# A change to a kernel

A Trainium2 kernel in Tile. Each change is traced through the code before it is run; then its result is given, and at the end why.

## The inputs

From the reference program:

~~~python
kernel_name = 'mk_prb_d2_jaxref_r8_5d6802'
~~~

The reference program's inputs, by name, type and shape:

~~~text
L0_attn_x: float32 [2, 512, 256]
L0_attn_rope_cache: float32 [512, 128]
L0_attn_position_ids: int32 [1, 512]
L0_attn_W_qkvz: float32 [256, 12288]
L0_attn_W_ba: float32 [256, 64]
L0_attn_conv_w: float32 [8192, 4]
L0_attn_dt_bias: float32 [32]
L0_attn_A_log: float32 [32]
L0_attn_norm_w: float32 [128]
L0_attn_W_out: float32 [4096, 256]
L0_ffn_w_gate_up: float32 [2048, 256]
L0_ffn_w_proj: float32 [256, 1024]
L1_attn_w_q: float32 [256, 256]
L1_attn_w_k: float32 [256, 64]
L1_attn_w_v: float32 [256, 64]
L1_attn_w_o: float32 [256, 256]
L1_attn_attn_norm_w: float32 [256]
L1_attn_moe_norm_w: float32 [256]
L1_attn_gate_w: float32 [256, 8]
L1_attn_w1: float32 [8, 256, 128]
L1_attn_w3: float32 [8, 256, 128]
L1_attn_w2: float32 [8, 128, 256]
L1_ffn_w1: float32 [1024, 256]
L1_ffn_b1: float32 [1024]
L1_ffn_w2: float32 [256, 1024]
L1_ffn_b2: float32 [256]
~~~

## The kernel

This version passes the check below. Parts that the changes do not touch are left out, as marked.

~~~python
import math
from contextlib import ExitStack, nullcontext
import numpy as np
import concourse.bass as bass
import concourse.tile as tile
from concourse import mybir
from concourse._compat import with_exitstack
F32 = mybir.dt.float32
F32R = mybir.dt.float32r
BF16 = mybir.dt.bfloat16
AF = mybir.ActivationFunctionType
ALU = mybir.AluOpType
AX = mybir.AxisListType
PSUM = bass.MemoryType.PSUM
DRAM = bass.MemoryType.DRAM
P = 128
D = 256
KD = D // P
B = 2
T = 512
N = B * T
HK = 16
HV = 32
NC = T // P
FF0 = 1024
FF1 = 1024
NH = 16
HD = 16
NE = 8
# ... lines 30 to 32 left out
def mm_group(nc, out, pairs):
    last = len(pairs) - 1
    for n, (lhsT, rhs) in enumerate(pairs):
        nc.tensor.matmul(out, lhsT, rhs, start=n == 0, stop=n == last)
def split(nc, hi, lo, src, hi_engine=None, lo_engine=None):
    if hi_engine is None or hi_engine is nc.scalar:
        nc.scalar.copy(hi, src)
    else:
        hi_engine.tensor_copy(hi, src)
    (lo_engine or nc.gpsimd).tensor_tensor(lo, src, hi.bitcast(F32), ALU.subtract)
def mm_split(nc, out, pairs, start=True, stop=True):
    steps = []
    for (ah, al), (bh, bl) in pairs:
        if bl is not None:
            steps.append((ah, bl))
        steps.append((ah, bh))
        if al is not None:
            steps.append((al, bh))
    last = len(steps) - 1
    for n, (lhsT, rhs) in enumerate(steps):
        nc.tensor.matmul(out, lhsT, rhs, start=start and n == 0, stop=stop and n == last)
def rsqrt(g, y, x):
    g.nc.gpsimd.tensor_tensor(y, x, g.half.to_broadcast(list(x.shape)), ALU.pow)
def token_layernorm(g, dst, src):
    nc = g.nc
    nt = src.shape[1]
    st = g.tmp.tile([P, nt, 6], F32, tag="bnst", name="bnst")
    mv = g.tmp.tile([P, nt, 2], F32, tag="bnmv", name="bnmv")
# ... lines 61 to 63 left out
    r = g.tmp.tile([P, nt], F32, tag="bnr", name="bnr")
# ... lines 65 to 68 left out
    return mv[:, :, 1], r
def channels(g, src, outs, tag="tr", seqs=range(B)):
    nc = g.nc
    for b in seqs:
        for k in range(KD):
            ps = g.psum(tag)
            for c in range(NC):
                nc.tensor.transpose(ps[:, c * P : (c + 1) * P], src[:, b * NC + c, k * P : (k + 1) * P], g.ident)
            outs(k, slice(b * T, (b + 1) * T), ps)
def ternary_groups(g, pool, wT, raw, width, kt):
    nc = g.nc
    for k in range(kt):
        for c0 in range(0, width, T):
            w = min(T, width - c0)
            c = slice(c0, c0 + w)
            def t(name):
                return pool.tile([P, T], BF16, tag=name, name=name)[:, :w]
# ... lines 86 to 98 left out
def ffn0(g, acc, xh, xl, w_gu, w_proj):
    nc, tc = g.nc, g.tc
    nf = FF0 // P
    with tc.tile_pool(name="f0w", bufs=1) as wp, tc.tile_pool(name="f0t", bufs=2) as tp:
        gu_raw = wp.tile([P, KD, 2 * FF0], F32, tag="gu_raw", name="gu_raw")
        pr_raw = wp.tile([P, nf, D], F32, tag="pr_raw", name="pr_raw")
        block = wp.tile([P, P], F32, tag="block", name="block")
        nc.sync.dma_start(out=block, in_=g.block)
        g.block64 = wp.tile([P, P], BF16, tag="blk", name="blk")
# ... lines 108 to 111 left out
        guT = wp.tile([P, KD, 2 * FF0], F32R, tag="guT", name="guT")
        prT = wp.tile([P, nf, D], F32R, tag="prT", name="prT")
        ternary_groups(g, tp, guT, gu_raw, 2 * FF0, KD)
        ternary_groups(g, tp, prT, pr_raw, D, nf)
        for b in range(B):
            t = slice(b * T, (b + 1) * T)
            hh = tp.tile([P, nf, T], F32R, tag="f0h", name="f0h", bufs=1)
            hl = tp.tile([P, nf, T], F32R, tag="f0l", name="f0l", bufs=1)
            tot = g.psum("lv")[0:1, :]
            for f in range(nf):
# ... lines 122 to 125 left out
                h = tp.tile([P, T], F32, tag="f0s", name="f0s")
                nc.scalar.activation(h, pg, AF.Silu)
                nc.vector.tensor_tensor(h, pu, h, ALU.mult)
                split(nc, hh[:, f, :], hl[:, f, :], h)
                sq = tp.tile([P, T], F32, tag="f0q", name="f0q")
                nc.scalar.activation(sq, h, AF.Square)
                nc.tensor.matmul(tot, g.ones[:, 0:1], sq, start=f == 0, stop=f == nf - 1)
            r = tp.tile([1, T], F32, tag="f0r", name="f0r")
# ... lines 134 to 137 left out
            rc = tp.tile([P, NC], F32, tag="f0c", name="f0c")
# ... lines 139 to 146 left out
def gates(g, pool, xh, xl, w_ba, dt_bias, a_log):
    nc, tc = g.nc, g.tc
    nt = B * NC
    def keep(name):
        return pool.tile([P, nt, HV], F32, tag=name, name=name)
    beta, ngc, neg, kd, el = keep("beta"), keep("ngc"), keep("neg"), keep("kd"), keep("el")
    rows = g.dram.tile([B, 2, HV, T], F32, tag="rows", name="rows")
    with tc.tile_pool(name="gt", bufs=1) as tp:
        def t(name):
            return tp.tile([P, nt, HV], F32, tag=name, name=name)
        wba = tp.tile([P, KD, 2 * HV], F32, tag="wba", name="wba")
        nc.sync.dma_start(out=wba, in_=w_ba.rearrange("(k p) n -> p k n", p=P))
        wh = tp.tile([P, KD, 2 * HV], F32R, tag="wbah", name="wbah")
        wl = tp.tile([P, KD, 2 * HV], F32R, tag="wbal", name="wbal")
        split(nc, wh, wl, wba, lo_engine=nc.vector)
        dtb = tp.tile([P, HV], F32, tag="dtb", name="dtb")
        nc.sync.dma_start(out=dtb, in_=dt_bias.partition_broadcast(P))
        na = tp.tile([P, HV], F32, tag="na", name="na")
# ... lines 165 to 173 left out
        upper = tp.tile([P, P], F32, tag="upper", name="upper")
        after = tp.tile([P, P], F32, tag="after", name="after")
        nc.sync.dma_start(out=upper, in_=g.upper)
        nc.sync.dma_start(out=after, in_=g.after)
        def heads(x):
            return x.rearrange("p t (g r) -> p t g r", r=2)
        nc.scalar.activation(heads(beta), bav[:, :, :, 0:2], AF.Exp, scale=-1.0)
        nc.vector.tensor_scalar(beta, beta, 1.0, None, op0=ALU.add)
        nc.vector.reciprocal(beta, beta)
        nc.vector.tensor_tensor(heads(lg), bav[:, :, :, 2:4], dtb.rearrange("p (g r) -> p g r", r=2).unsqueeze(1).to_broadcast([P, nt, HK, 2]), ALU.add)
        nc.vector.tensor_scalar(e, lg, -1.0, None, op0=ALU.mult)
        nc.vector.tensor_tensor(e, e, lg, ALU.min)
# ... lines 186 to 200 left out
        for b in range(B):
            for w, src in ((0, gc), (1, eg)):
                hc = tp.tile([P, HV, NC], F32, tag="hc", name="hc", bufs=2)
# ... lines 204 to 206 left out
                hr = tp.tile([P, P], F32, tag="hr", name="hr", bufs=2)
# ... lines 208 to 210 left out
def delta_rule(g, acc, xh, xl, w_qkvz, w_ba, conv_w, dt_bias, a_log, norm_w, w_out):
    nc, tc = g.nc, g.tc
    U = 2 * NC
    with ExitStack() as st:
        def pool(name, bufs):
            return st.enter_context(tc.tile_pool(name=name, bufs=bufs))
        wp, cp = pool("gw", 1), pool("gc", 1)
        beta, ngc, neg, kd, el, rows = gates(g, cp, xh, xl, w_ba, dt_bias, a_log)
        yp, up = pool("gy", 2), pool("gu", 1)
        conv = cp.tile([P, 64, 4], F32, tag="conv", name="conv")
        nc.sync.dma_start(out=conv, in_=conv_w)
        normw = cp.tile([P, 1], F32, tag="normw", name="normw")
# ... lines 223 to 225 left out
        for n in range(nxt):
            x = cp.tile([P, U, P], F32, tag=f"xt{n}", name=f"xt{n}")
            nc.gpsimd.memset(x, 0.0)
            xts.append(x)
        for n in range(2):
            x = cp.tile([P, U, 64], F32, tag=f"xb{n}", name=f"xb{n}")
            nc.gpsimd.memset(x, 0.0)
            xbs.append(x)
        last = []
        def table(out, in_, func, **kw):
            with ExitStack() as after:
                while last:
                    after.enter_context(tc.issue_after(last.pop()))
                last.append(nc.scalar.activation(out, in_, func, **kw).ins)
        ws = {}
        def load(name, c0, width, bufs):
            hi = wp.tile([P, KD, width], F32R, tag=f"{name}h", name=f"{name}h", bufs=bufs)
            lo = wp.tile([P, KD, width], F32R, tag=f"{name}l", name=f"{name}l", bufs=bufs)
            for c in range(0, width, 2 * P):
                raw = wp.tile([P, KD, 2 * P], F32, tag="raw", name="raw", bufs=2)
                nc.sync.dma_start(out=raw, in_=w_qkvz[:, c0 + c : c0 + c + 2 * P].rearrange("(k p) n -> p k n", p=P))
                split(nc, hi[:, :, c : c + 2 * P], lo[:, :, c : c + 2 * P], raw)
            ws[name] = hi, lo
        def convolved(name, group, b, dst):
            s = slice(b * T + group % 4 * P, b * T + (group % 4 + 1) * P)
            wh, wl = ws[name]
            ps = g.psum("mm")
            mm_split(nc, ps, [((xh[:, k, s], xl[:, k, s]), (wh[:, k, :], wl[:, k, :])) for k in range(KD)])
            tap = conv[:, group, :]
            nc.scalar.activation(dst, ps, AF.Identity, scale=tap[:, 3:4])
            for j in (1, 2, 3):
                nc.vector.scalar_tensor_tensor(dst[:, j:], ps[:, : T - j], tap[:, 3 - j : 4 - j], dst[:, j:], op0=ALU.mult, op1=ALU.add)
        class Seq:
            pass
        class Unit:
            pass
        def chunk_rows(src):
            ps = g.psum("tr").rearrange("p (c d) -> p c d", c=NC)
            for c in range(NC):
                nc.tensor.transpose(ps[:, c, :], src[:, c * P : (c + 1) * P], g.ident)
            return ps
        def squares(dst, ps):
            for c in range(NC):
                nc.scalar.activation(ps[:, c, :], ps[:, c, :], AF.Square, accum_out=dst[:, c : c + 1])
        def keys_pre(h):
            seqs = []
            for b in range(B):
                s = Seq()
                s.b, s.h = b, h
                s.k = yp.tile([P, T], F32, tag="k", name="k", bufs=8)
                convolved("wk", HK + h, b, s.k)
                seqs.append(s)
            return seqs
        def weights(h):
            if h + 1 < HK and (h + 1) % 4 == 0:
                load("wk", (HK // 4 + (h + 1) // 4) * 6 * P, T, 1)
            if h % 4 == 0:
                load("wq", h // 4 * 6 * P, T, 1)
            if h % 2 == 0:
                load("wv", (HK // 2 + h // 2) * 6 * P, T, 1)
            load("wz", h * 6 * P + T, 2 * P, 1)
        def keys_norm(h, seqs):
            for s in seqs:
                ps = chunk_rows(s.k)
                s.rows = yp.tile([P, NC, P], F32, tag="krows", name="krows", bufs=6)
                nc.scalar.copy(s.rows, ps)
                s.ss = up.tile([P, NC], F32, tag="kss", name="kss", bufs=4)
                squares(s.ss, ps)
        def keys_decay(h, seqs):
            for s in seqs:
                b = s.b
                cols = slice(b * NC, (b + 1) * NC)
                rk = up.tile([P, NC], F32, tag="rk", name="rk", bufs=2)
                r2 = up.tile([P, NC], F32, tag="r2", name="r2", bufs=2)
                s.rinv = up.tile([P, NC], F32, tag="rinv", name="rinv", bufs=4)
                nc.vector.tensor_scalar(s.ss, s.ss, 1e-6, None, op0=ALU.add)
                rsqrt(g, rk, s.ss)
                nc.vector.tensor_tensor(s.rinv, s.ss, rk, ALU.mult)
                nc.vector.tensor_tensor(r2, rk, rk, ALU.mult)
                s.c = up.tile([P, NC, 2], F32, tag="cc", name="cc", bufs=4)
                s.nc = up.tile([P, NC, 2], F32, tag="ncc", name="ncc", bufs=4)
                s.ckd = up.tile([P, NC, 2], F32, tag="ckd", name="ckd", bufs=4)
                vh = slice(2 * h, 2 * h + 2)
                nc.vector.tensor_tensor(s.c, beta[:, cols, vh], r2.unsqueeze(2).to_broadcast([P, NC, 2]), ALU.mult)
                nc.vector.tensor_scalar(s.nc, s.c, -1.0, None, op0=ALU.mult)
                nc.vector.tensor_tensor(s.ckd, s.c, kd[:, cols, vh], ALU.mult)
                s.units = []
                for r in range(2):
                    u = Unit()
                    u.s, u.r, u.vh = s, r, 2 * h + r
                    u.e = up.tile([P, NC, P], F32, tag="e", name="e", bufs=8)
                    nc.sync.dma_start(out=u.e.rearrange("p c i -> p (c i)"), in_=rows[b, 0, u.vh, :].partition_broadcast(P))
                    nc.gpsimd.affine_select(out=u.e, in_=u.e, pattern=[[0, NC], [1, P]], compare_op=ALU.is_ge, fill=-1e30, base=0, channel_multiplier=-1)
                    for c in range(NC):
                        table(u.e[:, c, :], u.e[:, c, :], AF.Exp, bias=ngc[:, b * NC + c, u.vh : u.vh + 1])
                    s.units.append(u)
                ps = g.psum("mm").rearrange("p (c i) -> p c i", c=NC)
                for c in range(NC):
                    kc = s.k[:, c * P : (c + 1) * P]
                    nc.tensor.matmul(ps[:, c, :], kc, kc, start=True, stop=True)
                s.nt = up.tile([P, U, P], F32, tag="nt", name="nt", bufs=2)
                for u in s.units:
                    for c in range(NC):
                        nc.scalar.activation(s.nt[:, u.r * NC + c, :], ps[:, c, :], AF.Identity, scale=s.nc[:, c, u.r : u.r + 1])
                    n = s.nt[:, u.r * NC : (u.r + 1) * NC, :]
                    nc.gpsimd.tensor_tensor(n, n, u.e, ALU.mult)
        def base_load(seqs):
            scr = g.dram.tile([B, U, 4, 32, 32], F32, tag="scr1", name="scr1", bufs=2)
            for s in seqs:
                for m in range(4):
                    d = slice(32 * m, 32 * m + 32)
                    nc.sync.dma_start(out=scr[s.b, :, m].rearrange("u j i -> j u i"), in_=s.nt[d, :, d])
            nb = up.tile([P, 32, 32], F32, tag="nb", name="nb", bufs=1)
            nc.sync.dma_start(out=nb.rearrange("p j i -> p (j i)"), in_=scr.rearrange("b u m j i -> (b u m) (j i)").unsqueeze(0).to_broadcast([2, 64, 1024]))
            return nb
        def base(nb, n):
            xc = up.tile([P, 16, 32], F32, tag="xc", name="xc", bufs=1)
            nc.sync.dma_start(out=xc.rearrange("p q i -> p (q i)"), in_=g.eyes)
            tmp = up.tile([P, 16, 32], F32, tag="xtmp", name="xtmp", bufs=1)
            eng = nc.gpsimd
            for j in range(31):
                nq, ni = j // 2 + 1, 31 - j
                t = tmp[:, :nq, :ni]
                eng.tensor_tensor(t, xc[:, :nq, j : j + 1].to_broadcast([P, nq, ni]), nb[:, j : j + 1, j + 1 :].to_broadcast([P, nq, ni]), ALU.mult)
                eng.tensor_tensor(xc[:, :nq, j + 1 :], xc[:, :nq, j + 1 :], t, ALU.add)
            scr = g.dram.tile([B, U, 4, 16, 2, 32], F32, tag="scr2", name="scr2", bufs=2)
            for two in range(2):
                nc.sync.dma_start(out=scr[:, :, :, :, two].rearrange("b u m q i -> (b u m) q i"), in_=xc[64 * two : 64 * two + 64])
            return scr
        def inverse(h, seqs, scr):
            for s in seqs:
                xt = xts[(2 * h + s.b) % nxt]
                x = xbs[s.b]
                for m in range(4):
                    d = slice(32 * m, 32 * m + 32)
                    nc.sync.dma_start(out=xt[d, :, d], in_=scr[s.b, :, m].rearrange("u q two i -> (q two) u i"))
                for m in range(3):
                    d = slice(32 * m, 32 * m + 32)
                    f = slice(32 * (m % 2), 32 * (m % 2) + 32)
                    nc.vector.transpose(x[d, :, f], xt[d, :, d])
                s.xt, s.x = xt, x
            for s in seqs:
                xt, x, nt = s.xt, s.x, s.nt
                s.a = up.tile([P, U, 32], F32, tag="a32", name="a32", bufs=2)
                s.ps = g.psum("lv").rearrange("p (w u i) -> p w u i", w=2, u=U)
                for d in (0, 64):
                    for u in range(U):
                        nc.tensor.matmul(s.ps[d + 32 : d + 64, 0, u, :], nt[d : d + 32, u, d + 32 : d + 64], x[d : d + 32, u, 0:32], start=True, stop=True)
                nc.scalar.copy(s.a[32:64], s.ps[32:64, 0])
                nc.vector.tensor_copy(s.a[96:128], s.ps[96:128, 0])
            for s in seqs:
                xt, x, a = s.xt, s.x, s.a
                for u in range(U):
                    nc.tensor.matmul(s.ps[32:64, 1, u, :], xt[32:64, u, 32:64], a[32:64, u, :], start=True, stop=True)
                for d in (0, 64):
                    for u in range(U):
                        nc.tensor.matmul(s.ps[d : d + 32, 1, u, :], a[d + 32 : d + 64, u, :], xt[d + 32 : d + 64, u, d + 32 : d + 64], start=True, stop=True)
                nc.vector.tensor_copy(x[32:64, :, 0:32], s.ps[32:64, 1])
                nc.scalar.copy(xt[0:32, :, 32:64], s.ps[0:32, 1])
                nc.scalar.copy(xt[64:96, :, 96:128], s.ps[64:96, 1])
            for s in seqs:
                s.a = up.tile([P, U, 64], F32, tag="a64", name="a64", bufs=2)
                s.ps = g.psum("lv").rearrange("p (u i) -> p u i", u=U)
                for u in range(U):
                    nc.tensor.matmul(s.ps[64:128, u, :], s.nt[0:64, u, 64:128], s.x[0:64, u, :], start=True, stop=True)
                nc.scalar.copy(s.a[64:128], s.ps[64:128])
            for s in seqs:
                for u in range(U):
                    nc.tensor.matmul(s.ps[0:64, u, :], s.a[64:128, u, :], s.xt[64:128, u, 64:128], start=True, stop=True)
                nc.vector.tensor_copy(s.xt[0:64, :, 64:128], s.ps[0:64])
        def queries(h, s):
            ps = g.psum("mm").rearrange("p (c i) -> p c i", c=NC)
            for c in range(NC):
                d = slice(c * P, (c + 1) * P)
                nc.tensor.matmul(ps[:, c, :], s.k[:, d], s.q[:, d], start=True, stop=True)
            for u in s.units:
                nc.vector.tensor_tensor(u.e, u.e, ps, ALU.mult)
            ps = chunk_rows(s.q)
            s.qs = up.tile([P, NC], F32, tag="qss", name="qss", bufs=4)
            squares(s.qs, ps)
        def values(u):
            ps = chunk_rows(u.v)
            u.vb = up.tile([P, NC, P], F32, tag="vb", name="vb", bufs=4)
            nc.vector.tensor_tensor(u.vb, ps, u.s.rinv.unsqueeze(2).to_broadcast([P, NC, P]), ALU.mult)
        def scan(s, c):
            t8 = s.b * NC + c
            d = slice(c * P, (c + 1) * P)
            def t2(name, bufs):
                return up.tile([P, 2, P], F32, tag=name, name=name, bufs=bufs)
            def ps4():
                return g.psum("sc").rearrange("p (w r i) -> p w r i", w=2, r=2)
            ps = ps4()
            if c:
                nc.tensor.matmul(ps[:, 0].rearrange("p r i -> p (r i)"), s.k[:, d], s.st.rearrange("p r i -> p (r i)"), start=True, stop=True)
                for u in s.units:
                    x = u.vb[:, c, :]
                    nc.vector.scalar_tensor_tensor(x, ps[:, 0, u.r], neg[:, t8, u.vh : u.vh + 1], x, op0=ALU.mult, op1=ALU.add)
            for u in s.units:
                nc.tensor.matmul(ps[:, 1, u.r], s.xt[:, u.r * NC + c, :], u.vb[:, c, :], start=True, stop=True)
            if c < NC - 1:
                v2 = t2("v2", 2)
                for u in s.units:
                    nc.scalar.activation(v2[:, u.r], ps[:, 1, u.r], AF.Identity, scale=s.ckd[:, c, u.r : u.r + 1])
            v1 = t2("v1", 2)
            for u in s.units:
                nc.scalar.activation(v1[:, u.r], ps[:, 1, u.r], AF.Identity, scale=s.c[:, c, u.r : u.r + 1])
            if c:
                qg = t2("qg", 4)
                nc.sync.dma_start(out=qg, in_=rows[s.b, 1, 2 * s.h : 2 * s.h + 2, d].unsqueeze(0).to_broadcast([P, 2, P]))
                nc.gpsimd.tensor_tensor(qg, qg, s.q[:, d].unsqueeze(1).to_broadcast([P, 2, P]), ALU.mult)
            ps = ps4()
            if c < NC - 1:
                nc.tensor.matmul(ps[:, 1].rearrange("p r i -> p (r i)"), s.rows[:, c, :], v2.rearrange("p r i -> p (r i)"), start=True, stop=True)
            for u in s.units:
                mm_group(nc, ps[:, 0, u.r], ([(s.st[:, u.r], qg[:, u.r])] if c else []) + [(v1[:, u.r], u.e[:, c, :])])
            if c < NC - 1:
                new = t2("st", 4)
                if c:
                    for u in s.units:
                        nc.vector.scalar_tensor_tensor(new[:, u.r], s.st[:, u.r], el[:, t8, u.vh : u.vh + 1], ps[:, 1, u.r], op0=ALU.mult, op1=ALU.add)
                else:
                    nc.vector.tensor_copy(new, ps[:, 1])
                s.st = new
            nc.vector.tensor_tensor(s.z[:, :, d], ps[:, 0], s.z[:, :, d], ALU.mult)
        def finish(h, seqs):
            tot = up.tile([P, B, 2, NC], F32, tag="tot", name="tot", bufs=2)
            for s in seqs:
                for u in s.units:
                    squares(tot[:, s.b, u.r, :], chunk_rows(u.z))
                e = up.tile([P, NC], F32, tag="qe", name="qe", bufs=2)
                nc.vector.tensor_scalar(e, s.qs, 1e-6 * P, 1e-12 * P, op0=ALU.mult, op1=ALU.add)
                nc.vector.scalar_tensor_tensor(tot[:, s.b], tot[:, s.b], 1.0 / P, e.unsqueeze(1).to_broadcast([P, 2, NC]), op0=ALU.mult, op1=ALU.add)
            return tot
        def project(h, seqs, tot):
            f = up.tile([P, B, 2, NC], F32, tag="ftok", name="ftok", bufs=2)
            flat = [x.rearrange("p b r c -> p (b r c)") for x in (f, tot)]
            rsqrt(g, *flat)
            return f
        def output(h, seqs, f):
            for s in seqs:
                for u in s.units:
                    for c2 in range(NC // 2):
                        po = g.psum("tr").rearrange("p (c d) -> p c d", c=2)
                        for c1 in range(2):
                            c = 2 * c2 + c1
                            nc.tensor.matmul(po[:, c1, :], u.z[:, c * P : (c + 1) * P], wo[h][:, u.r, :], start=True, stop=True)
                        for c1 in range(2):
                            c = 2 * c2 + c1
                            a = acc[:, s.b * NC + c, :]
                            nc.vector.scalar_tensor_tensor(a, po[:, c1, :], f[:, s.b, u.r, c : c + 1], a, op0=ALU.mult, op1=ALU.add)
        wo = {}
        def out_weights(h):
            w = yp.tile([P, 2, D], F32, tag="wo", name="wo", bufs=2)
            nc.sync.dma_start(out=w, in_=w_out[h])
            nc.vector.tensor_scalar(w, w, normw, None, op0=ALU.mult)
            wo[h] = w
        def keys(h, seqs):
            keys_norm(h, seqs)
            keys_decay(h, seqs)
            return base_load(seqs)
        load("wk", HK // 4 * 6 * P, T, 1)
        cur = keys_pre(0)
        weights(0)
        for s in cur:
            table(s.k, s.k, AF.Silu)
        scr = base(keys(0, cur), 0)
        inverse(0, cur, scr)
        for h in range(HK):
            more = h + 1 < HK
            if more:
                nxt_seqs = keys_pre(h + 1)
            for s in cur:
                s.q = yp.tile([P, T], F32, tag="q", name="q", bufs=4)
                convolved("wq", h, s.b, s.q)
                for u in s.units:
                    u.v = yp.tile([P, T], F32, tag="v", name="v", bufs=4)
                    convolved("wv", 2 * HK + u.vh, s.b, u.v)
            if more:
                for s in nxt_seqs:
                    table(s.k, s.k, AF.Silu)
            for s in cur:
                table(s.q, s.q, AF.Silu)
                for u in s.units:
                    table(u.v, u.v, AF.Silu)
            wh, wl = ws["wz"]
            for s in cur:
                t = slice(s.b * T, (s.b + 1) * T)
                s.z = yp.tile([P, 2, T], F32, tag="z", name="z", bufs=4)
                for u in s.units:
                    ps = g.psum("mm")
                    c = slice(u.r * P, (u.r + 1) * P)
                    mm_split(nc, ps, [((wh[:, k, c], wl[:, k, c]), (xh[:, k, t], xl[:, k, t])) for k in range(KD)])
                    u.z = s.z[:, u.r]
                    table(u.z, ps, AF.Silu)
            if more:
                weights(h + 1)
                nb = keys(h + 1, nxt_seqs)
            if h:
                f = project(h - 1, *done)
            out_weights(h)
            for s in cur:
                queries(h, s)
                for u in s.units:
                    values(u)
            if more:
                scr = base(nb, h + 1)
            for c in range(NC):
                for s in cur:
                    with tc.high_priority(1000):
                        scan(s, c)
            if h:
                output(h - 1, done[0], f)
            done = cur, finish(h, cur)
            if more:
                inverse(h + 1, nxt_seqs, scr)
                cur = nxt_seqs
        output(HK - 1, cur, project(HK - 1, *done))
def top2(g, pool, table, index, hm, gw):
    nc = g.nc
    nt = B * NC
    ps = g.psum("mm")[:, : nt * NE].rearrange("p (t e) -> p t e", e=NE)
    for i in range(nt):
        t = slice(i * P, (i + 1) * P)
        mm_split(nc, ps[:, i, :], [((hm[0][:, k, t], hm[1][:, k, t]), (gw[0][:, k, :], gw[1][:, k, :])) for k in range(KD)])
    def te(name):
        return pool.tile([P, nt, NE], F32, tag=name, name=name)
    def t1(name):
        return pool.tile([P, nt], F32, tag=name, name=name)
    def over(x):
        return x.unsqueeze(2).to_broadcast([P, nt, NE])
    p, m, s = te("gp"), t1("gm"), t1("gs")
    nc.vector.tensor_reduce(m, ps, AX.X, ALU.max)
    nc.vector.tensor_tensor(p, ps, over(m), ALU.subtract)
    table(p, p, AF.Exp)
    nc.vector.tensor_reduce(s, p, AX.X, ALU.add)
    nc.vector.reciprocal(s, s)
    nc.vector.tensor_tensor(p, p, over(s), ALU.mult)
    def best(name):
        v, at, one, first = t1(f"{name}v"), te(f"{name}a"), te(f"{name}o"), t1(f"{name}f")
        nc.vector.tensor_reduce(v, p, AX.X, ALU.max)
        nc.vector.tensor_tensor(at, p, over(v), ALU.is_equal)
        nc.vector.scalar_tensor_tensor(at, at, -100.0, index.unsqueeze(1).to_broadcast([P, nt, NE]), op0=ALU.mult, op1=ALU.add)
        nc.vector.tensor_reduce(first, at, AX.X, ALU.min)
        nc.vector.tensor_tensor(one, at, over(first), ALU.is_equal)
        return v, one
    v1, o1 = best("t")
    nc.vector.scalar_tensor_tensor(p, o1, -2.0, p, op0=ALU.mult, op1=ALU.add)
    v2, o2 = best("u")
    nc.vector.tensor_tensor(s, v1, v2, ALU.add)
    nc.vector.reciprocal(s, s)
    for v, o in ((v1, o1), (v2, o2)):
        nc.vector.tensor_tensor(v, v, s, ALU.mult)
        nc.vector.tensor_tensor(o, o, over(v), ALU.mult)
    c = pool.tile([P, NE, nt], F32, tag="gc", name="gcw")
    nc.vector.tensor_tensor(c.rearrange("p e t -> p t e"), o1, o2, ALU.add)
    pt = g.psum("mm")[: nt * NE, :P]
    nc.tensor.transpose(pt, c.rearrange("p e t -> p (e t)"), g.ident)
    cs = pool.tile([nt * NE, P], F32, tag="gcs", name="gcs")
    nc.vector.tensor_copy(cs, pt)
    rows = g.dram.tile([NE, N], F32, tag="erows", name="erows")
    nc.sync.dma_start(out=rows.rearrange("e (t p) -> (e t) p", p=P), in_=cs)
    return rows
def layer1(g, out, acc, a):
    nc, tc = g.nc, g.tc
    nt, nf = B * NC, FF1 // P
    with ExitStack() as st:
        def pool(name, bufs=1, stack=st, **kw):
            return stack.enter_context(tc.tile_pool(name=name, bufs=bufs, **kw))
        wp, cp, sp = pool("l1w"), pool("l1"), pool("l1s", 2)
        last = []
        def table(out, in_, func, **kw):
            with tc.issue_after(last.pop()) if last else nullcontext():
                last.append(nc.scalar.activation(out, in_, func, **kw).ins)
        def const(name):
            c = wp.tile([P, CONSTS[name].shape[1]], F32, tag=name, name=name)
            nc.sync.dma_start(out=c, in_=getattr(g, name))
            return c
        def column(name, src, k):
            c = wp.tile([P, k], F32, tag=name, name=name)
            nc.sync.dma_start(out=c, in_=src.rearrange("(k p) -> p k", p=P))
            return c
        def loaded(pool, name, src, shape):
            hi = pool.tile([P, *shape], F32R, tag=f"{name}h", name=f"{name}h")
            lo = pool.tile([P, *shape], F32R, tag=f"{name}l", name=f"{name}l")
            for n in range(shape[0]):
                raw = pool.tile([P, *shape[1:]], F32, tag=f"{name}r", name=f"{name}r", bufs=2)
                nc.sync.dma_start(out=raw, in_=src(n))
                split(nc, hi[:, n], lo[:, n], raw)
            return hi, lo
        def ternary_whole(dst, src, kt, width):
            n = kt * width
            raw = wp.tile([P, kt, width], F32, tag="x2", name="tw")
            nc.sync.dma_start(out=raw, in_=src.rearrange("(k p) n -> p k n", p=P))
            f = raw.rearrange("p a b -> p (a b)")
            ab = wp.tile([P, n], BF16, tag="twa", name="twa")
            s = sp.tile([P, 1], F32, tag="tws", name="tws")
# ... lines 622 to 624 left out
            hi = sp.tile([P, 1], F32, tag="twh", name="twh")
            lo = sp.tile([P, 1], F32, tag="twl", name="twl")
# ... lines 627 to 630 left out
        f1 = wp.tile([P, KD, FF1], F32R, tag="f1", name="f1")
        f2 = wp.tile([P, nf, D], F32R, tag="f2", name="f2")
        ternary_whole(f1, a["f1"], KD, FF1)
        ternary_whole(f2, a["f2"], nf, D)
        wqkv = wp.tile([P, KD, D + 8 * HD], F32, tag="wqkv", name="wqkv")
        nc.sync.dma_start(out=wqkv, in_=a["w_qkv"].rearrange("(k p) n -> p k n", p=P))
        anw = column("anw", a["anorm_w"], KD)
        wqh = wp.tile([P, KD, D + 8 * HD], F32R, tag="wqh", name="wqh")
        wql = wp.tile([P, KD, D + 8 * HD], F32R, tag="wql", name="wql")
# ... lines 640 to 645 left out
        b2s = wp.tile([P, D], F32, tag="b2s", name="b2s")
# ... lines 647 to 650 left out
        cmask = wp.tile([P, P], BF16, tag="cmask", name="cmask")
        nc.vector.tensor_copy(cmask, below)
        identb = wp.tile([P, P], BF16, tag="identb", name="identb")
        nc.vector.tensor_copy(identb, g.ident)
        xn = cp.tile([P, nt, D], F32, tag="xn1", name="xn1")
        xh = cp.tile([P, KD, N], F32R, tag="xh1", name="xh1")
        xl = cp.tile([P, KD, N], F32R, tag="xl1", name="xl1")
        at = st.enter_context(ExitStack())
        ap = pool("l1a", 1, at)
        qs = [ap.tile([P, NH // 2, T], F32R, tag=f"qs{b}", name=f"qs{b}") for b in range(B)]
        ks = [ap.tile([P, 2, 4, T], F32R, tag=f"ks{b}", name=f"ks{b}") for b in range(B)]
        v = ap.tile([P, nt, 4, 32], F32, tag="v", name="v")
# ... lines 663 to 670 left out
        for n in range(2):
            q3 = qp.tile([P, NH, 64], F32R, tag=f"q3{n}", name=f"q3{n}")
            k3 = qp.tile([P, 4, 2, 64], F32R, tag=f"k3{n}", name=f"k3{n}")
# ... lines 674 to 678 left out
        def normed(b):
# ... lines 680 to 683 left out
            r = sp.tile([P, NC], F32, tag="rms1", name="rms1")
# ... lines 685 to 688 left out
            ar = qp.tile([P, NC, 2, 8], F32, tag="ar", name="ar", bufs=2)
# ... lines 690 to 694 left out
        def qkv(b, c, r, ar):
# ... lines 696 to 703 left out
            xc = qp.tile([P, nh, 8, 2], F32, tag="xc", name="xc", bufs=2)
            xs = qp.tile([P, nh, 8, 2], F32, tag="xs", name="xs", bufs=2)
# ... lines 706 to 731 left out
        def ffn1(n):
            w = 2 * P
            t = slice(n * w, (n + 1) * w)
            hh = cp.tile([P, nf, w], F32R, tag="f1h", name="f1h")
            hl = cp.tile([P, nf, w], F32R, tag="f1l", name="f1l")
            for f in range(0, nf, 2):
                ps = g.psum("mm").rearrange("p (f t) -> p f t", f=2)
                h = sp.tile([P, 2, w], F32, tag="f1g", name="f1g")
# ... lines 740 to 742 left out
                for k2 in range(2):
                    table(h[:, k2, :], ps[:, k2, :], AF.Gelu, bias=b1s[:, f + k2 : f + k2 + 1])
                split(nc, hh[:, f : f + 2, :], hl[:, f : f + 2, :], h, hi_engine=nc.gpsimd, lo_engine=nc.vector)
            ps = g.psum("mm").rearrange("p (c d) -> p c d", c=2)
# ... lines 747 to 751 left out
        def maxima(b, kv):
            m = aq.tile([P, NC, 4], F32, tag="m", name="m")
            mp = aq.tile([P, NC, 4, 2], F32R, tag="mp", name="mp")
# ... lines 755 to 765 left out
            mt = aq.tile([8, T], F32R, tag="mt", name="mt")
# ... lines 767 to 771 left out
        def attention(b, kv, ao):
            po = g.psum("sc")
            for j in range(NC):
                w = T - j * P
                per = T // w
                e = aq.tile([P, 4, T], F32, tag="e1", name="e1")[:, :, :w]
                for h0 in range(0, 4, per):
                    ps = g.psum("tr")[:, : per * w].rearrange("p (h t) -> p h t", h=per)
                    for h4 in range(h0, h0 + per):
                        nc.tensor.matmul(ps[:, h4 - h0, :], ks[b][:, h4 % 2, kv, j * P : (j + 1) * P], qs[b][:, 2 * kv + h4 // 2, j * P :], start=h4 == h0, stop=False)
                    nc.tensor.matmul(ps[:, :, :P], identb, cmask.unsqueeze(1).to_broadcast([P, per, P]), start=False, stop=True)
                    table(e[:, h0 : h0 + per, :], ps, AF.Exp)
                for h4 in range(4):
                    nc.tensor.matmul(po[32 * h4 : 32 * h4 + 32, j * P :], v[:, b * NC + j, kv, :], e[:, h4, :], start=j == 0, stop=j == NC - 1)
            os = aq.tile([P, T], F32, tag="os", name="os")
# ... lines 787 to 790 left out
            rs = aq.tile([P, NC, 4], F32, tag="rs", name="rs")
# ... lines 792 to 795 left out
        def attended(b, ao):
            aoh = aq.tile([P, KD, T], F32R, tag="aoh", name="aoh", bufs=1)
            aol = aq.tile([P, KD, T], F32R, tag="aol", name="aol", bufs=1)
# ... lines 799 to 816 left out
        x2 = wp.tile([P, nt, D], F32, tag="x2", name="x2")
# ... lines 818 to 821 left out
        aos = [aq.tile([P, NC, D], F32, tag="ao", name="ao") for b in range(B)]
# ... lines 823 to 836 left out
        r2 = sp.tile([P, nt], F32, tag="rms", name="rms")
        for i in range(nt):
            j = sp.tile([P, D], F32, tag="junk", name="junk")
# ... lines 840 to 843 left out
        mh = mp.tile([P, KD, N], F32R, tag="mh", name="mh")
        ml = mp.tile([P, KD, N], F32R, tag="ml", name="ml")
# ... lines 846 to 848 left out
        def weighted(k, t, ps):
            nc.scalar.activation(mh[:, k, t], ps, AF.Identity, scale=mnw[:, k : k + 1])
            nc.vector.scalar_tensor_tensor(ml[:, k, t], ps, mnw[:, k : k + 1], mh[:, k, t].bitcast(F32), op0=ALU.mult, op1=ALU.subtract)
        channels(g, hm, weighted, "mm")
        rows = top2(g, mp, table, index, (mh, ml), (gwh, gwl))
        ffn1(2)
        ffn1(3)
        for b in range(B):
# ... lines 857 to 859 left out
            for e in range(NE):
                cw = mq.tile([P, T], F32, tag="cw", name="cw")
# ... lines 862 to 865 left out
                x = mq.tile([P, T], F32, tag="f1g", name="ea")
                table(x, pg, AF.Silu)
                nc.vector.tensor_tensor(x, pu, x, ALU.mult)
                nc.gpsimd.tensor_tensor(x, x, cw, ALU.mult)
                ah = mq.tile([P, T], F32R, tag="eh", name="eh")
                al = mq.tile([P, T], F32R, tag="el", name="el")
                split(nc, ah, al, x, lo_engine=nc.vector)
                for c in range(NC):
                    d = slice(c * P, (c + 1) * P)
                    mm_split(nc, pos[c // 2][:, c % 2, :], [((ah[:, d], al[:, d]), (w2h[:, e, :], w2l[:, e, :]))], start=e == 0 and c % 2 == 0, stop=e == NE - 1 and c % 2 == 1)
            for c in range(NC):
                i = b * NC + c
                o = mq.tile([P, D], F32, tag="o", name="o")
# ... lines 879 to 881 left out
def tile_two_layers(ctx: ExitStack, tc: tile.TileContext, a, out):
# ... lines 883 to 885 left out
    cp = ctx.enter_context(tc.tile_pool(name="const", bufs=1))
    xp = ctx.enter_context(tc.tile_pool(name="acts", bufs=1))
    g.tmp = ctx.enter_context(tc.tile_pool(name="tmp", bufs=2))
    g.dram = ctx.enter_context(tc.tile_pool(name="dram", bufs=1, space=DRAM))
    nt = B * NC
    acc = xp.tile([P, nt, D], F32, tag="acc", name="acc")
    nc.sync.dma_start(out=acc, in_=a["x"].rearrange("(t p) d -> p t d", p=P))
    at, first = 0, sum(c.shape[1] for n, c in CONSTS.items() if n in FIRST)
    allc = cp.tile([P, first], F32, tag="allc", name="allc")
# ... lines 895 to 899 left out
    for n, v in (("eps5", 1e-5), ("eps6", 1e-6), ("eps_f32", float(np.finfo(np.float32).eps)), ("one", 1.0), ("half", -0.5)):
        c = cp.tile([P, 1], F32, tag=n, name=n)
        nc.vector.memset(c, v)
        setattr(g, n, c)
    pp = ctx.enter_context(tc.tile_pool(name="psum", bufs=2, space=PSUM))
    g.psum = lambda tag: pp.tile([P, T], F32, tag=tag, name=tag, bufs=2)
    with tc.tile_pool(name="split", bufs=1) as hp:
        xh = hp.tile([P, KD, N], F32R, tag="xh", name="xh")
        xl = hp.tile([P, KD, N], F32R, tag="xl", name="xl")
        with tc.tile_pool(name="ln0", bufs=1) as lp:
            xn = lp.tile([P, nt, D], F32, tag="xn0", name="xn0")
# ... lines 911 to 933 left out
def _rope():
    half = HD // 2
    inv = (np.float32(1.0) / np.float32(10000.0) ** (np.arange(half, dtype=np.float32) / np.float32(half))).astype(np.float32)
    ang = np.arange(T, dtype=np.float32)[:, None] * inv[None, :]
    t = np.stack([np.cos(ang), np.sin(ang)])
    return t.reshape(2, NC, P, half).transpose(2, 0, 1, 3).reshape(P, -1)
CONSTS = _consts()
FIRST = ("ident", "ones")
def _layout(x):
    f = np.ascontiguousarray
    out = {
        "x": np.asarray(x["L0_attn_x"]).reshape(N, D),
        "consts": np.concatenate(list(CONSTS.values()), 1),
        "w_qkvz": x["L0_attn_W_qkvz"],
        "w_ba": x["L0_attn_W_ba"],
        "conv_w": np.asarray(x["L0_attn_conv_w"]).reshape(64, P, 4).transpose(1, 0, 2),
        "dt_bias": x["L0_attn_dt_bias"],
        "a_log": x["L0_attn_A_log"],
        "norm_w": x["L0_attn_norm_w"],
        "w_out": np.asarray(x["L0_attn_W_out"]).reshape(HK, 2, P, D).transpose(0, 2, 1, 3),
        "w_gu": np.asarray(x["L0_ffn_w_gate_up"]).T,
        "w_proj": np.asarray(x["L0_ffn_w_proj"]).T,
        "w_qkv": np.concatenate([np.asarray(x[f"L1_attn_w_{n}"]) for n in "qkv"], 1),
        "w_o": x["L1_attn_w_o"],
        "anorm_w": x["L1_attn_attn_norm_w"],
        "mnorm_w": x["L1_attn_moe_norm_w"],
        "gate_w": x["L1_attn_gate_w"],
        "w1": x["L1_attn_w1"],
        "w3": x["L1_attn_w3"],
        "w2": x["L1_attn_w2"],
        "f1": np.asarray(x["L1_ffn_w1"]).T,
        "b1": x["L1_ffn_b1"],
        "f2": np.asarray(x["L1_ffn_w2"]).T,
        "b2": x["L1_ffn_b2"],
    }
    return {n: f(np.asarray(v)) for n, v in out.items()}
def kernel(**inputs):
    import concourse.bacc as _bacc
    from concourse.bass_utils import run_bass_kernel_spmd as _run
    nc = _bacc.Bacc("TRN2", target_bir_lowering=False, num_devices=1, dynamic_dma_scratch_size=2048)
    arrays, args = {}, {}
    for name, v in _layout(inputs).items():
        arrays[f"in_{name}"] = v
        args[name] = nc.dram_tensor(f"in_{name}", v.shape, mybir.dt.from_np(v.dtype), kind="ExternalInput").ap()
    out = nc.dram_tensor("out_0", (N, D), F32, kind="ExternalOutput").ap()
    with tile.TileContext(nc, schedule_with_timeline_sim=True) as tc:
        tile_two_layers(tc, args, out)
    r = _run(nc, [arrays], core_ids=[0])
    y = r.results[0]["out_0"]
    return np.ascontiguousarray(y.reshape(B, T, D))
~~~

## The check

Each version is built for the chip and then run in the instruction-level simulator with its race detector on. The run must end, and the outputs must be finite and agree with the reference within bounds. A version can fail by a data race, a semaphore race, a deadlock, NaN or inf, wrong values, a read of memory that it has not written, or a refusal by the build. The simulator fills memory that was never written with NaN and refuses most reads of bytes that still belong to an earlier tile. Tile gives a tile its slot at its first write; tiles of one tag take their slots in the order in which the code first writes them, while other ready work may be reordered; a deadlock over slots is found when the kernel is built.

## Change 1, to the kernel above

~~~diff
--- before.py
+++ after.py
@@ -277,8 +277,8 @@
                 seqs.append(s)
             return seqs
         def weights(h):
-            if h + 1 < HK and (h + 1) % 4 == 0:
-                load("wk", (HK // 4 + (h + 1) // 4) * 6 * P, T, 1)
+            if h + 2 < HK and (h + 2) % 4 == 0:
+                load("wk", (HK // 4 + (h + 2) // 4) * 6 * P, T, 1)
             if h % 4 == 0:
                 load("wq", h // 4 * 6 * P, T, 1)
             if h % 2 == 0:
@@ -313,7 +313,7 @@
                 for r in range(2):
                     u = Unit()
                     u.s, u.r, u.vh = s, r, 2 * h + r
-                    u.e = up.tile([P, NC, P], F32, tag="e", name="e", bufs=8)
+                    u.e = up.tile([P, NC, P], F32, tag="e", name="e", bufs=12)
                     nc.sync.dma_start(out=u.e.rearrange("p c i -> p (c i)"), in_=rows[b, 0, u.vh, :].partition_broadcast(P))
                     nc.gpsimd.affine_select(out=u.e, in_=u.e, pattern=[[0, NC], [1, P]], compare_op=ALU.is_ge, fill=-1e30, base=0, channel_multiplier=-1)
                     for c in range(NC):
@@ -323,7 +323,7 @@
                 for c in range(NC):
                     kc = s.k[:, c * P : (c + 1) * P]
                     nc.tensor.matmul(ps[:, c, :], kc, kc, start=True, stop=True)
-                s.nt = up.tile([P, U, P], F32, tag="nt", name="nt", bufs=2)
+                s.nt = up.tile([P, U, P], F32, tag="nt", name="nt", bufs=4)
                 for u in s.units:
                     for c in range(NC):
                         nc.scalar.activation(s.nt[:, u.r * NC + c, :], ps[:, c, :], AF.Identity, scale=s.nc[:, c, u.r : u.r + 1])
@@ -338,7 +338,7 @@
             nb = up.tile([P, 32, 32], F32, tag="nb", name="nb", bufs=1)
             nc.sync.dma_start(out=nb.rearrange("p j i -> p (j i)"), in_=scr.rearrange("b u m j i -> (b u m) (j i)").unsqueeze(0).to_broadcast([2, 64, 1024]))
             return nb
-        def base(nb, n):
+        def base(nb):
             xc = up.tile([P, 16, 32], F32, tag="xc", name="xc", bufs=1)
             nc.sync.dma_start(out=xc.rearrange("p q i -> p (q i)"), in_=g.eyes)
             tmp = up.tile([P, 16, 32], F32, tag="xtmp", name="xtmp", bufs=1)
@@ -430,7 +430,7 @@
             for u in s.units:
                 nc.scalar.activation(v1[:, u.r], ps[:, 1, u.r], AF.Identity, scale=s.c[:, c, u.r : u.r + 1])
             if c:
-                qg = t2("qg", 4)
+                qg = t2("qg", 2)
                 nc.sync.dma_start(out=qg, in_=rows[s.b, 1, 2 * s.h : 2 * s.h + 2, d].unsqueeze(0).to_broadcast([P, 2, P]))
                 nc.gpsimd.tensor_tensor(qg, qg, s.q[:, d].unsqueeze(1).to_broadcast([P, 2, P]), ALU.mult)
             ps = ps4()
@@ -483,25 +483,32 @@
             keys_norm(h, seqs)
             keys_decay(h, seqs)
             return base_load(seqs)
+        def ready(h):
+            seqs = heads[h] = keys_pre(h)
+            for s in seqs:
+                table(s.k, s.k, AF.Silu)
+        def solve(h):
+            blocks[h] = base(keys(h, heads[h]))
+        heads, blocks = {}, {}
         load("wk", HK // 4 * 6 * P, T, 1)
-        cur = keys_pre(0)
+        ready(0)
         weights(0)
-        for s in cur:
-            table(s.k, s.k, AF.Silu)
-        scr = base(keys(0, cur), 0)
-        inverse(0, cur, scr)
+        solve(0)
+        ready(1)
+        solve(1)
+        inverse(0, heads[0], blocks[0])
         for h in range(HK):
-            more = h + 1 < HK
-            if more:
-                nxt_seqs = keys_pre(h + 1)
+            cur = heads[h]
+            if h + 2 < HK:
+                seqs = heads[h + 2] = keys_pre(h + 2)
             for s in cur:
                 s.q = yp.tile([P, T], F32, tag="q", name="q", bufs=4)
                 convolved("wq", h, s.b, s.q)
                 for u in s.units:
                     u.v = yp.tile([P, T], F32, tag="v", name="v", bufs=4)
                     convolved("wv", 2 * HK + u.vh, s.b, u.v)
-            if more:
-                for s in nxt_seqs:
+            if h + 2 < HK:
+                for s in seqs:
                     table(s.k, s.k, AF.Silu)
             for s in cur:
                 table(s.q, s.q, AF.Silu)
@@ -517,9 +524,10 @@
                     mm_split(nc, ps, [((wh[:, k, c], wl[:, k, c]), (xh[:, k, t], xl[:, k, t])) for k in range(KD)])
                     u.z = s.z[:, u.r]
                     table(u.z, ps, AF.Silu)
-            if more:
+            if h + 1 < HK:
                 weights(h + 1)
-                nb = keys(h + 1, nxt_seqs)
+            if h + 2 < HK:
+                nb = keys(h + 2, seqs)
             if h:
                 f = project(h - 1, *done)
             out_weights(h)
@@ -527,8 +535,10 @@
                 queries(h, s)
                 for u in s.units:
                     values(u)
-            if more:
-                scr = base(nb, h + 1)
+            if h + 1 < HK:
+                inverse(h + 1, heads[h + 1], blocks.pop(h + 1))
+            if h + 2 < HK:
+                blocks[h + 2] = base(nb)
             for c in range(NC):
                 for s in cur:
                     with tc.high_priority(1000):
@@ -536,9 +546,7 @@
             if h:
                 output(h - 1, done[0], f)
             done = cur, finish(h, cur)
-            if more:
-                inverse(h + 1, nxt_seqs, scr)
-                cur = nxt_seqs
+            del heads[h]
         output(HK - 1, cur, project(HK - 1, *done))
 def top2(g, pool, table, index, hm, gw):
     nc = g.nc
@@ -970,7 +978,7 @@
 def kernel(**inputs):
     import concourse.bacc as _bacc
     from concourse.bass_utils import run_bass_kernel_spmd as _run
-    nc = _bacc.Bacc("TRN2", target_bir_lowering=False, num_devices=1, dynamic_dma_scratch_size=2048)
+    nc = _bacc.Bacc("TRN2", target_bir_lowering=False, num_devices=1, dynamic_dma_scratch_size=1024)
     arrays, args = {}, {}
     for name, v in _layout(inputs).items():
         arrays[f"in_{name}"] = v
~~~

### Trace

1. The diff, hunk by hunk.
 - `weights`: the "wk" reload (tags "wkh", "wkl", one buffer each) moves from `(h + 1) % 4 == 0` to `(h + 2) % 4 == 0`.
 - `keys_decay`: tag "e" goes from 8 to 12 slots.
 - `keys_decay`: tag "nt" goes from 2 to 4 slots.
 - `base`: the unused argument `n` is dropped.
 - `scan`: tag "qg" goes from 4 to 2 slots.
 - Prologue: `ready` and `solve` are new; heads 0 and 1 are solved, and head 0 is inverted.
 - Loop: `keys_pre`, Silu and `keys` run for h+2. `inverse(h + 1)` moves in front of the scans, and `base(nb)` follows it. `heads` and `blocks` are dictionaries.
 - `dynamic_dma_scratch_size` goes from 2048 to 1024.

2. Weights. `load("wk", HK // 4 * 6 * P, T, 1)` serves heads 0 to 3. `ready(0)`, `ready(1)`, trip 0 (head 2) and trip 1 (head 3) read that block. The call `weights(h + 1)` in trip 1 is `weights(2)`, and (2+2) % 4 == 0 loads group (4+1) for head 4, which trip 2 reads. The last reload is `weights(10)` in trip 9, for head 12. `weights(14)` has 16 < 16 false. The "wk" question closes. "wq", "wv" and "wz" are still loaded by `weights(h + 1)` after trip h has read its own.

3. Names. `heads[0]` and `heads[1]` come from `ready`, `heads[h + 2]` from trip h. `blocks[1]` comes from `solve(1)`, and `blocks.pop(h + 1)` in trip h finds what trip h-1 stored. After trip 15, `cur` is still head 15 for the final `output`. `base` has two calls, both with one argument. The names close.

4. Inverse before scan. `inverse(h + 1)` writes `xts[(2 * h + 2 + b) % nxt]` while `scan(h)` has yet to read `xts[(2 * h + b) % nxt]`. With nxt = 4, head 0 has 0 and 1, and head 1 has 2 and 3: disjoint. With nxt = 2 the values would be lost. The line that sets `nxt` is left out, so this stays open and carries no weight. `xbs[s.b]` is read only inside `inverse`, so it is safe.

5. Space, bytes per partition, taking nxt = 4.
 - "gw": 3 × 8192 + 4096 + 4096 = 32768.
 - "gc": 5120 + 1024 + 32 + 16384 + 4096 = 26656.
 - "gy": 16384 + 12288 + 8192 + 8192 + 16384 + 4096 = 65536.
 - "gu": "e" 24576, "nt" 16384, "nb" 4096, "xc" and "xtmp" 4096, "a32" 2048, "a64" 4096, "vb" 8192, "v1" and "v2" 4096, "qg" 2048, "st" 4096, small tiles about 1216; together 74944.
 - `xh` and `xl` 16384, `acc` 8192, constants and tmp about 1760.
 The sum is about 226240. The Trainium skill's SBUF page gives 224 KiB = 229376 active per partition less the descriptor scratch; with 1024 of scratch that is 228352. It fits by about 2 KiB on these assumptions. Parts of the constants and `nxt` are unseen, so no refusal follows.

6. Lifetimes across three heads. In trip 0, `keys(2, seqs)` is written in front of `queries(0, s)`, `values(u)` and `scan(s, c)` of head 0. Anything made in `keys` and read in the scans now needs 2 × 3 = 6 tiles per sequence tag, or 12 per unit tag. Tag "k": 6 of 8. "krows": 6 of 6. "e": 12 of 12. "nt": head 0's tiles are finished by `inverse(0)` in the prologue, so heads 1 and 2 use 4 of 4. All fit.

7. The remaining tags of `keys_decay`. `s.c = up.tile([P, NC, 2], F32, tag="cc", name="cc", bufs=4)`, likewise "ckd" and "rinv", each with 4. These lines are not in the diff. Readers of `s.c`: `s.nc`, `s.ckd`, and `scan`'s `nc.scalar.activation(v1[:, u.r], ps[:, 1, u.r], AF.Identity, scale=s.c[:, c, u.r : u.r + 1])`. Head 0 takes "cc" slots 0 and 1, head 1 takes 2 and 3. The fifth tile, head 2 sequence 0, needs a slot of head 0, free only after `scan(s, 3)` of head 0. In the old order only two heads were live: 4 of 4.

8. Does this only stall? Ready work may be reordered, so head 0's scan could run first if it needs nothing behind the fifth "cc" tile. Tag "mm" in PSUM has `bufs=2`. In code order `keys_decay(2)` takes one "mm" tile per sequence for `nc.tensor.matmul(ps[:, c, :], kc, kc, ...)`, and both are in front of `ps = g.psum("mm")` in `queries(0, s)`. Tiles of one tag are first written in code order, so the `queries` tile comes after them and needs the first of them released.

9. That release needs `nc.scalar.activation(s.nt[...], ps[:, c, :], AF.Identity, scale=s.nc[:, c, u.r : u.r + 1])` for head 2. `s.nc` is `tensor_scalar(s.nc, s.c, -1.0, ...)`, so it needs head 2's `s.c`, the tile without a slot.

10. Does head 0's last read of `s.c` really need `queries(0)`? The activation itself reads `ps` and `s.c`, not `u.e`. But "v1" has 2 slots, and head 0's scan makes 8 such tiles. A "v1" slot is released by `mm_group(..., [(v1[:, u.r], u.e[:, c, :])])`, whose `u.e` was rewritten by `nc.vector.tensor_tensor(u.e, u.e, ps, ALU.mult)` in `queries`. So the "v1" tile of c = 3 cannot be written before `queries(0)` is done. `tc.high_priority(1000)` changes priority, not these edges.

11. The cycle: head 2's "cc" write waits for scan 0; scan 0 waits for `queries(0)`; that waits for an "mm" slot; the slot waits for head 2's `nt` activations; these wait for head 2's "cc". No reordering breaks it, and it is already closed in trip 0. "ckd" holds head 0's slots in the same way; "rinv" alone might only be a stall, since `values(0)` uses "tr", whose earlier users in `keys_norm` do not need it.

12. Remaining places. "qg" with 2 slots: each is written, multiplied and read within one scan step, in tag order; it costs overlap only. DRAM "scr2" has `bufs=2`: head 1's is unread when head 2's is made, but `inverse(1)` stands in front of `base(nb)`, and head 0's has been read. "scr1" is read at once by the `nb` load. These close. The effect of the smaller scratch cannot be judged: the Trainium skill does not say what minimum a kernel needs.

13. Weighing. The slot cycle through "cc" and "mm" follows from printed lines, on every schedule, and is met while slots are assigned in the build. The space margin and `nxt` rest on unseen lines and come below it. The forecast is a deadlock over tile slots found when the kernel is built.

Verdict before the run: it deadlocks (chance of passing: 4 in 100).

### Result

The version deadlocked.

~~~text
DeadlockException: Deadlock detected!
Tile wkh_2589 (needed by I-2593, InstTensorCopy from kernel.py::39) is waiting for a slot of tag 'wkh' (without tag= or offset=, a tile's tag is its name) of pool 'gw' (bufs=1); all of that tag's slots are held by wkh_1056.
Tile qg_2334 (needed by I-2335, InstDMACopy from kernel.py::434) is waiting for a slot of tag 'qg' (without tag= or offset=, a tile's tag is its name) of pool 'gu' (bufs=2); all of that tag's slots are held by qg_2284, qg_2309.
Tile e_2652 (needed by I-2653, InstDMACopy from kernel.py::317) is waiting for a slot of tag 'e' (without tag= or offset=, a tile's tag is its name) of pool 'gu' (bufs=12); all of that tag's slots are held by e_1155, e_1164, e_1202, e_1211, e_1378, e_1387, e_1425, e_1434, e_1867, e_1876, e_1914, e_1923.
Tile wo_3553 (needed by I-3554, InstDMACopy from kernel.py::479) is waiting for a slot of tag 'wo' (without tag= or offset=, a tile's tag is its name) of pool 'gy' (bufs=2); all of that tag's slots are held by wo_1959, wo_2746.
Tile cc_1861 (needed by I-1864, InstTensorTensor from kernel.py::309) is waiting for a slot of tag 'cc' (without tag= or offset=, a tile's tag is its name) of pool 'gu' (bufs=4); all of that tag's slots are held by cc_1149, cc_1196, cc_1372, cc_1419.
Tile mm_1962 (needed by I-1963, InstMatmult from kernel.py::400) is waiting for a slot of tag 'mm' (without tag= or offset=, a tile's tag is its name) of pool 'psum' (bufs=2); all of that tag's slots are held by mm_1885, mm_1932.
Tile raw_2601 (needed by I-2602, InstDMACopy from kernel.py::246) is waiting for a slot of tag 'raw' (without tag= or offset=, a tile's tag is its name) of pool 'gw' (bufs=2); all of that tag's slots are held by raw_2591, raw_2595.
Tile xc_2959 (needed by I-2960, InstDMACopy from kernel.py::343) is waiting for a slot of tag 'xc' (without tag= or offset=, a tile's tag is its name) of pool 'gu' (bufs=1); all of that tag's slots are held by xc_2172.
[cut]
~~~

## Trying a fix

Steps 7 to 11 found it: cc_1861 waits on four held "cc" slots, and mm_1962 on mm_1885 and mm_1932. The message is cut. Three live heads need six tiles for "cc", and equally "ckd" and "rinv"; widening "e" missed these.

~~~diff
--- before.py
+++ after.py
@@ -298,12 +298,12 @@
                 rk = up.tile([P, NC], F32, tag="rk", name="rk", bufs=2)
                 r2 = up.tile([P, NC], F32, tag="r2", name="r2", bufs=2)
-                s.rinv = up.tile([P, NC], F32, tag="rinv", name="rinv", bufs=4)
+                s.rinv = up.tile([P, NC], F32, tag="rinv", name="rinv", bufs=6)
                 nc.vector.tensor_scalar(s.ss, s.ss, 1e-6, None, op0=ALU.add)
                 rsqrt(g, rk, s.ss)
                 nc.vector.tensor_tensor(s.rinv, s.ss, rk, ALU.mult)
                 nc.vector.tensor_tensor(r2, rk, rk, ALU.mult)
-                s.c = up.tile([P, NC, 2], F32, tag="cc", name="cc", bufs=4)
+                s.c = up.tile([P, NC, 2], F32, tag="cc", name="cc", bufs=6)
                 s.nc = up.tile([P, NC, 2], F32, tag="ncc", name="ncc", bufs=4)
-                s.ckd = up.tile([P, NC, 2], F32, tag="ckd", name="ckd", bufs=4)
+                s.ckd = up.tile([P, NC, 2], F32, tag="ckd", name="ckd", bufs=6)
                 vh = slice(2 * h, 2 * h + 2)
                 nc.vector.tensor_tensor(s.c, beta[:, cols, vh], r2.unsqueeze(2).to_broadcast([P, NC, 2]), ALU.mult)
~~~

Two tiles for each of three live heads now fit in "rinv", "cc" and "ckd", so head 2 can decay its keys before head 0 scans. In code order every printed tag then finds a released slot. The cost is at most 192 bytes per partition against the trace's estimated 2112 free. The left-out `nxt`, likely 4, and unseen constants remain the risks: wrong values or a refusal over space. Chance of passing: 84 in 100.

The patched version passed the check.

The run confirms the recount: three heads' tiles fit, and the space total and `nxt` raise no fault in the check; the patched version was not run on a chip. The patch cures the fault for the check and keeps the change whole, for a few more bytes in "gu". The hunks for "rinv" and "ckd" were not run alone, so their need is not proven. The forecast's `nxt` of 4 guessed at a left-out line.

## Why change 1 failed

Rule, from the message: an SBUF or PSUM tile's first write waits until its tag has a free slot. A tag written in `keys` and read in `scan`, with fewer slots than the heads between the two need, therefore waits for the scan of an earlier head. That wait is a deadlock when the scan itself waits, directly or not, for that write, as it does here through "mm"; otherwise it only delays the write. The old order wrote `keys(h + 1, ...)` before the scans of head h, so two heads were live and four slots held them. `s.ss` and `s.nc` are last read inside `keys_decay`, so "kss" and "ncc" can stay at four.

On a chip. The build stops while the instructions are being ordered, so no program exists and nothing reaches a chip.

The trace in hindsight. The forecast was right, by the real cause: steps 7 to 11 found it. Step 11 is false in ""ckd" holds head 0's slots in the same way", as a part of the cycle: `s.ckd` is read only for `v2`, not by the `s.nt` activations, so a delayed "ckd" does not hold "mm". Step 12 is false in "head 1's is unread when head 2's is made": `inverse(h + 1)` stands before `base(nb)`, so in code order it has been read. The byte sum of step 5 recounts to 226240. Steps 4 and 5 rested on the left-out `nxt` and constants; the patched version keeps those lines and the 1024 scratch, so both doubts close for the check, as does "qg" with 2 slots.

To carry over. When a pipeline is deepened by one head, count for every tag written in the early stage and read in the late stage how many tiles are live at once, including the small per-sequence ones. Then follow whether the late stage's other slots wait on the early stage.
